# A change to a kernel

A Trainium2 kernel in Tile. Each change is traced through the code before it is run; then its result is given, and at the end why.

## The inputs

From the reference program:

~~~python
kernel_name = 'mk_recurrent_d1_jaxref_r2_9564ea'
_drawn_inputs = setup_inputs
def setup_inputs(seed: int=0):
    np.random.seed(seed)
    _w = jnp.asarray
    def _L0_attn_setup():
        import jax, jax.numpy as jnp
        import numpy as np
        D_MODEL = 1024
        N_HEADS = 16
        HEAD_DIM = D_MODEL // N_HEADS
        SCALE = HEAD_DIM ** (-0.5)
        key = jax.random.key(seed)
        ks = jax.random.split(key, 9)
        B, L, D = (4, 2048, D_MODEL)
        s = 1.0 / np.sqrt(D)
        inp = {'x': jax.random.normal(ks[0], (B, L, D), dtype=jnp.float32)}
        inp['Wq'] = jax.random.normal(ks[1], (D, D), dtype=jnp.float32) * s
        inp['bq'] = jnp.zeros((D,), dtype=jnp.float32)
        inp['Wk'] = jax.random.normal(ks[2], (D, D), dtype=jnp.float32) * s
        inp['bk'] = jnp.zeros((D,), dtype=jnp.float32)
        inp['Wv'] = jax.random.normal(ks[3], (D, D), dtype=jnp.float32) * s
        inp['bv'] = jnp.zeros((D,), dtype=jnp.float32)
        inp['Wo'] = jax.random.normal(ks[4], (D, D), dtype=jnp.float32) * s
        inp['bo'] = jnp.zeros((D,), dtype=jnp.float32)
        return inp
    _L0_attn_in = _L0_attn_setup()
    def _L0_ffn_setup():
        import jax, jax.numpy as jnp
        import numpy as np
        E = 8
        K = 2
        CAP = 256
        H = 1024
        F = 4096
        key = jax.random.key(seed)
        ks = jax.random.split(key, 6)
        inp = {'hidden_states': jax.random.normal(ks[0], (2, 512, H), jnp.float32), 'router_w': jax.random.normal(ks[1], (E, H), jnp.float32) * (0.01 / np.sqrt(H)), 'w1': jax.random.normal(ks[2], (F, H), jnp.float32) * (1.0 / np.sqrt(H)), 'b1': jax.random.normal(ks[3], (F,), jnp.float32) * 0.01, 'w2': jax.random.normal(ks[4], (H, F), jnp.float32) * (1.0 / np.sqrt(F)), 'b2': jax.random.normal(ks[5], (H,), jnp.float32) * 0.01}
        return inp
    _L0_ffn_in = _L0_ffn_setup()
    _d = {'L0_attn_x': _L0_attn_in['x'], 'L0_attn_Wq': _L0_attn_in['Wq'], 'L0_attn_bq': _L0_attn_in['bq'], 'L0_attn_Wk': _L0_attn_in['Wk'], 'L0_attn_bk': _L0_attn_in['bk'], 'L0_attn_Wv': _L0_attn_in['Wv'], 'L0_attn_bv': _L0_attn_in['bv'], 'L0_attn_Wo': _L0_attn_in['Wo'], 'L0_attn_bo': _L0_attn_in['bo'], 'L0_ffn_router_w': _L0_ffn_in['router_w'], 'L0_ffn_w1': _L0_ffn_in['w1'], 'L0_ffn_b1': _L0_ffn_in['b1'], 'L0_ffn_w2': _L0_ffn_in['w2'], 'L0_ffn_b2': _L0_ffn_in['b2']}
    _x0 = _d['L0_attn_x']
    _d['L0_attn_x'] = jax.random.normal(jax.random.fold_in(jax.random.key(seed), 1), (4, 1024, 1024), dtype=_x0.dtype)
    del _x0
    return _d
def setup_inputs(seed=0):
    import zlib
    import numpy as np
    out = dict(_drawn_inputs(seed))
    spreads = {'L0_attn_bq': (0.0, 0.432),
     'L0_attn_bk': (0.0, 0.333),
     'L0_attn_bv': (0.0, 0.1),
     'L0_attn_bo': (0.0, 2.0)}
    factors = {'L0_ffn_b1': 8.0, 'L0_ffn_b2': 8.0}
    for name, (base, spread) in spreads.items():
        noise = np.random.default_rng([zlib.crc32(name.encode()), seed]).standard_normal(out[name].shape)
        drawn = base * np.exp(spread * noise) if base else spread * noise
        out[name] = jnp.asarray(drawn.astype(out[name].dtype))
    for name, factor in factors.items():
        out[name] = (out[name] * factor).astype(out[name].dtype)
    return out
~~~

## The kernel

This version passes the check below.

~~~python
from contextlib import ExitStack
import concourse.bass as bass
import concourse.tile as tile
from concourse import bass_isa, mybir
from concourse._compat import with_exitstack
from concourse.masks import make_identity, make_upper_triangular
F32 = mybir.dt.float32
F32R = mybir.dt.float32r
BF16 = mybir.dt.bfloat16
I32 = mybir.dt.int32
AF = mybir.ActivationFunctionType
ALU = mybir.AluOpType
AX = mybir.AxisListType
PSUM = bass.MemoryType.PSUM
DRAM = bass.MemoryType.DRAM
P = 128
NT = 4096
D = 1024
NF = 4096
NE = 8
CAP = 256
NSEL = NE * CAP
HEAD = NSEL + CAP
L = 1024
BT = 512
HALF = BT // 2
NJ = BT // P
DC = D // P
NQ = 4
KC = 2
NK = DC // KC
NC = NT // P
EPS = 1e-5
AHEAD = 3
@with_exitstack
def kernel_body(
    ctx: ExitStack,
    tc: tile.TileContext,
    x: bass.AP,
    wq: bass.AP,
    wk: bass.AP,
    wv: bass.AP,
    w1: bass.AP,
    w2: bass.AP,
    wo: bass.AP,
    rw: bass.AP,
    bias: bass.AP,
    rows: bass.AP,
    out: bass.AP,
):
    nc = tc.nc
    cp = ctx.enter_context(tc.tile_pool(name="const", bufs=1))
    big = ctx.enter_context(tc.tile_pool(name="big", bufs=1))
    wp = ctx.enter_context(tc.tile_pool(name="wp", bufs=AHEAD))
    tp = ctx.enter_context(tc.tile_pool(name="tp", bufs=2))
    dp = ctx.enter_context(tc.tile_pool(name="dp", bufs=1, space=DRAM))
    mmp = ctx.enter_context(tc.tile_pool(name="mmp", bufs=4, space=PSUM))
    trp = ctx.enter_context(tc.tile_pool(name="trp", bufs=2, space=PSUM))
    kvs = dp.tile([NT, D], F32, name="kvs")
    lst = dp.tile([NT, 2], I32, name="lst")
    kp_scope = tc.tile_pool(name="kp", bufs=1)
    kp = kp_scope.__enter__()
    ident = cp.tile([P, P], F32, name="ident")
    make_identity(nc, ident)
    tri = kp.tile([P, P], BF16, name="tri")
    make_upper_triangular(nc, tri, val=1.0, diag=True)
    ones_b = kp.tile([P, P], BF16, name="ones_b")
    nc.gpsimd.memset(ones_b, 1.0)
    ones = kp.tile([P, BT], F32, name="ones")
    nc.gpsimd.memset(ones, 1.0)
    mhalf = cp.tile([P, 1], F32, name="mhalf")
    nc.gpsimd.memset(mhalf, -0.5)
    ssum = kp.tile([2 * NE, NE], F32, name="ssum")
    nc.gpsimd.tensor_tensor(
        ssum, ident[: 2 * NE, 0:NE], ident[: 2 * NE, NE : 2 * NE], ALU.add
    )
    x0 = big.tile([P, 2, NJ, D], F32, tag="hc", bufs=1, name="x0")
    for j in range(NJ):
        nc.sync.dma_start(x0[:, 0, j], x[j * P : (j + 1) * P, :])
    zero = x0[:, 1, 0]
    lg = kp.tile([P, NE, NC], F32, name="lg")
    carry = kp.tile([P, DC], F32, name="carry")
    leasti = kp.tile([P, 1], I32, name="leasti")
    def load_piece(pool, src, n):
        wr = pool.tile([P, DC, P], F32, tag="wr", name=f"wr_{n}")
        nc.sync.dma_start(wr, src)
        return wr
    def split_piece(pool, wr, n):
        ws = pool.tile([P, 2, DC, P], F32R, tag="ws", name=f"ws_{n}")
        split((ws[:, 0], ws[:, 1]), wr)
        return ws
    class Stream:
        def __init__(self, pool, ahead, srcs, name):
            self.pool, self.ahead, self.srcs, self.name = pool, ahead, srcs, name
            self.loaded, self.split, self.used = [], [], 0
        def load(self, upto):
            while len(self.loaded) < min(upto, len(self.srcs)):
                n = f"{self.name}{len(self.loaded)}"
                self.loaded.append(load_piece(self.pool, self.srcs[len(self.loaded)], n))
        def prepare(self, upto):
            while len(self.split) < min(upto, len(self.srcs)):
                j = len(self.split)
                self.load(j + 1)
                self.split.append(split_piece(self.pool, self.loaded[j], f"{self.name}{j}"))
        def next(self, ahead=None):
            i = self.used
            self.used += 1
            self.prepare(i + (ahead or self.ahead))
            self.load(i + 2 * self.ahead - 1)
            return self.split[i]
    def products(ps, ws, mv, c0=0, c1=BT):
        for k in range(DC):
            nc.tensor.matmul(ps, ws[:, 0, k], mv[:, 0, k, c0:c1], start=k == 0, stop=False)
            nc.tensor.matmul(ps, ws[:, 0, k], mv[:, 1, k, c0:c1], start=False, stop=False)
            nc.tensor.matmul(ps, ws[:, 1, k], mv[:, 0, k, c0:c1], start=False, stop=k == DC - 1)
    def row_products(ps, ws, mv, k0, j, first, last):
        cols = slice(j * P, (j + 1) * P)
        w = ws.rearrange("p h (k n) m -> p h k (n m)", k=KC)
        for k in range(KC):
            a, z = first and k == 0, last and k == KC - 1
            hi, lo = mv[:, 0, k0 + k, cols], mv[:, 1, k0 + k, cols]
            nc.tensor.matmul(ps, hi, w[:, 0, k], start=a, stop=False)
            nc.tensor.matmul(ps, hi, w[:, 1, k], start=False, stop=False)
            nc.tensor.matmul(ps, lo, w[:, 0, k], start=False, stop=z)
    def by_rows(mv, n, evacuate):
        for half in range(2):
            ps = [
                mmp.tile([P, BT], F32, tag="mm", name=f"{n}_{half}_{j}") for j in range(NJ)
            ]
            for kp in range(NK):
                ws = stream.next()
                for j in range(NJ):
                    row_products(ps[j], ws, mv, kp * KC, j, kp == 0, kp == NK - 1)
                    if kp == NK - 1:
                        evacuate(j, half, ps[j])
                step()
    def split(dst, src):
        nc.scalar.copy(dst[0], src)
        nc.vector.tensor_tensor(dst[1], src, dst[0].bitcast(F32), ALU.subtract)
    def apart(ins, group):
        tc.declare_no_dep(ins.ins, group=group, reason="rows of their own")
        tc.add_to_no_dep_group(group, ins.ins)
    tasks = []
    def put(items, at=0, every=1):
        for i, stages in enumerate(items):
            for k, stage in enumerate(stages, at + i * every):
                while len(tasks) <= k:
                    tasks.append([])
                if stage:
                    tasks[k].append(stage)
    def step():
        if tasks:
            for t in tasks.pop(0):
                t()
    def finish():
        while tasks:
            step()
    def moments(xin, n):
        st = tp.tile([P, 2, 6], F32, tag="st", name=f"st_{n}")
        for h in range(2):
            nc.vector.bn_stats(st[:, h], xin[:, h * 512 : (h + 1) * 512])
        mv = tp.tile([P, 2], F32, tag="mv", bufs=3, name=f"mv_{n}")
        nc.vector.bn_aggr(mv, st)
        ve = tp.tile([P, 1], F32, tag="ve", bufs=3, name=f"ve_{n}")
        nc.vector.tensor_scalar(ve, mv[:, 1:2], EPS, None, ALU.add)
        r = tp.tile([P, 1], F32, tag="r", bufs=3, name=f"r_{n}")
        nc.gpsimd.tensor_tensor(r, ve, mhalf, ALU.pow)
        return mv, ve, r
    def normed(xin, mv, ve, r, n):
        t = tp.tile([P, 1], F32, tag="nt", name=f"nt_{n}")
        nc.vector.scalar_tensor_tensor(t, r, r, ve, ALU.mult, ALU.mult)
        nc.vector.tensor_scalar(t, t, -0.5, 1.5, ALU.mult, ALU.add)
        nc.vector.tensor_tensor(r, r, t, ALU.mult)
        xn = tp.tile([P, D], F32, tag="xn", name=f"xn_{n}")
        nc.vector.tensor_scalar(xn, xin, mv[:, 0:1], r, ALU.subtract, ALU.mult)
        return xn
    def transposed(src, n):
        pt = trp.tile([P, DC, P], F32, tag="tr", name=f"pt_{n}")
        for k in range(DC):
            nc.tensor.transpose(pt[:, k], src[:, k * P : (k + 1) * P], ident)
        return pt
    def prep_item(load, xt, j, n, lag=0):
        t = {}
        def rows():
            t["x"], t["store"] = load()
        def stats():
            if t["store"] is not None:
                nc.sync.dma_start(t["store"], t["x"])
            t["m"] = moments(t["x"], n)
        def norm():
            t["n"] = normed(t["x"], *t["m"], n)
        def turn():
            pt = transposed(t["n"], n)
            cols = slice(j * P, (j + 1) * P)
            split((xt[:, 0, :, cols], xt[:, 1, :, cols]), pt)
        return [rows] + [None] * lag + [stats, norm, turn]
    def load_rows(b, j, store):
        xin = tp.tile([P, D], F32, tag="xin", bufs=3, name=f"xin_{b}_{j}_{store}")
        r0 = b * BT + j * P
        nc.sync.dma_start(xin, x[r0 : r0 + P, :])
        return xin, out[r0 : r0 + P, :] if store else None
    def router(xt, b, j0, j1):
        w = (j1 - j0) * P
        cols = slice(j0 * P, j1 * P)
        pl = mmp.tile([P, BT], F32, tag="mm", name=f"pl_{b}_{j0}")[:, :w]
        for k in range(DC):
            for h in range(2):
                nc.tensor.matmul(
                    pl, rws[:, k], xt[:, h, k, cols],
                    start=k == 0 and h == 0, stop=k == DC - 1 and h == 1,
                )
        lt = tp.tile([2 * NE, BT], F32, tag="t512", bufs=5, name=f"lt_{b}_{j0}")
        nc.scalar.copy(lt[:, :w], pl[: 2 * NE])
        def total():
            pr = mmp.tile([P, NJ, NE], F32, tag="mm", name=f"pr_{b}_{j0}")
            for j in range(j1 - j0):
                nc.tensor.matmul(pr[:, j], lt[:, j * P : (j + 1) * P], ssum, start=True, stop=True)
            nc.vector.tensor_copy(
                lg[:, :, b * NJ + j0 : b * NJ + j1],
                pr[:, : j1 - j0].rearrange("p j e -> p e j"),
            )
        return total
    def prep_items(xt, b, j0=0, j1=NJ, store=True):
        return [
            prep_item(lambda j=j: load_rows(b, j, store), xt, j, f"{b}_{j}") for j in range(j0, j1)
        ]
    def router_item(xt, b, j0=0, j1=NJ):
        t = {}
        def logits():
            t["total"] = router(xt, b, j0, j1)
        return [logits, lambda: t["total"]()]
    def put_block(xt, b, j0=0, j1=NJ, at=0, every=2, store=True):
        put(prep_items(xt, b, j0, j1, store), at, every)
        put([router_item(xt, b, j0, j1)], at + (j1 - j0 - 1) * every + 4)
    def elu1(ps, bcol, n, w):
        kb = tp.tile([P, BT], F32, tag="t512", bufs=5, name=f"kb_{n}")[:, :w]
        nc.scalar.activation(kb, ps, AF.Identity, bias=bcol)
        ex = tp.tile([P, BT], F32, tag="t512", bufs=5, name=f"ex_{n}")[:, :w]
        nc.vector.tensor_scalar(ex, kb, 0.0, None, ALU.min)
        nc.scalar.activation(ex, ex, AF.Exp)
        step()
        nc.vector.scalar_tensor_tensor(kb, kb, 1.0, ex, ALU.add, ALU.max)
        return kb
    stores = []
    def store_sums():
        while stores:
            stores.pop(0)()
    class Part:
        def __init__(self, xt, b, c0=0, c1=BT):
            self.xt, self.b, self.c0, self.c1 = xt, b, c0, c1
            self.w, self.r0 = c1 - c0, b * BT + c0
        def chunk(self, e):
            self.n = f"{self.b}_{self.c0}_{e}"
            self.ps = [
                mmp.tile([P, BT], F32, tag="mm", name=f"p{a}_{self.n}")[:, : self.w]
                for a in "kv"
            ]
        def products(self, i, ws, c0=0, c1=None):
            c1 = self.w if c1 is None else c1
            products(self.ps[i][:, c0:c1], ws, self.xt, self.c0 + c0, self.c0 + c1)
        def keys(self, e):
            self.ph = elu1(self.ps[0], bk[:, e : e + 1], self.n, self.w)
        def sums(self, e):
            ph, w, r0, nj = self.ph, self.w, self.r0, self.w // P
            nc.vector.scalar_tensor_tensor(
                ph, self.ps[1], bv[:, e : e + 1], ph, ALU.add, ALU.mult
            )
            ks = tp.tile([P, BT], F32, tag="t512", bufs=5, name=f"ks_{self.n}")[:, :w]
            nc.vector.tensor_tensor_scan(
                ks, ones[:, :w], ph, 0.0 if r0 % L == 0 else carry[:, e : e + 1],
                ALU.mult, ALU.add,
            )
            nc.gpsimd.tensor_copy(carry[:, e : e + 1], ks[:, w - 1 : w])
            def store(n=self.n):
                pt = trp.tile([P, DC, P], F32, tag="tr", name=f"pks_{n}")[:, :nj]
                for j in range(nj):
                    nc.tensor.transpose(pt[:, j], ks[:, j * P : (j + 1) * P], ident)
                sg = tp.tile([P, NJ, P], F32, tag="t512", bufs=5, name=f"sg_{n}")[:, :nj]
                nc.scalar.copy(sg, pt)
                nc.scalar.dma_start(
                    kvs[r0 : r0 + w, e * P : (e + 1) * P].rearrange("(j p) e -> p j e", p=P), sg
                )
            stores.append(store)
    def kv_block(parts, stream, early=[], last=False):
        for e in range(DC):
            for p in parts:
                p.chunk(e)
            done = 0
            if early and e == 0:
                done = BT // 2
                ws = [stream.next(1), stream.next(1)]
                for i in range(2):
                    parts[0].products(i, ws[i], 0, done)
                    while early:
                        early.pop(0)()
                stream.prepare(stream.used + stream.ahead - 1)
            for i in range(2):
                at_end = last and e == DC - 1 and i == 1
                w = ws[i] if done else stream.next(1 if at_end else None)
                for p in parts:
                    p.products(i, w, done)
                    if i == 0:
                        store_sums()
                        p.keys(e)
                    else:
                        p.sums(e)
                        step()
        if last:
            store_sums()
    def routing(rp, ncol):
        def t3(name, dt=F32):
            return rp.tile([P, NE, ncol], dt, name=f"{name}_{ncol}")
        def t2(name, dt=F32):
            return rp.tile([P, ncol], dt, name=f"{name}_{ncol}")
        def over_e(a):
            return a.rearrange("p e c -> p c e")
        def wide(a):
            return a.unsqueeze(1).to_broadcast([P, NE, ncol])
        w = NE * 2 * ncol
        lgs = lg[:, :, :ncol]
        ex = t3("exl")
        z = t2("z")
        tid_i = t2("tid_i", I32)
        tid = t2("tid")
        oh = rp.tile([P, NE, 2, ncol], BF16, name=f"oh_{ncol}")
        ohf = oh.rearrange("p e k c -> p (e k c)")
        keep_on = rp.tile([P, NE, 2 * ncol], F32, name=f"keep_on_{ncol}")
        rank = t3("rank")
        row = rp.tile([P, ncol, 2], I32, name=f"row_{ncol}")
        slot = t2("slot", I32)
        def constants():
            nc.gpsimd.iota(
                rank, pattern=[[-1, NE], [0, ncol]], base=NE, channel_multiplier=0,
                allow_small_or_imprecise_dtypes=True,
            )
            nc.gpsimd.iota(tid_i, pattern=[[P, ncol]], base=0, channel_multiplier=1)
            nc.gpsimd.tensor_copy(tid, tid_i)
            nc.gpsimd.memset(keep_on, 1.0)
            nc.gpsimd.memset(keep_on[:, :, 0:1], 0.0)
        def best():
            m1, mx = t2("m1"), t2("mx")
            key, lg2 = t3("key"), t3("lg2")
            for k in range(2):
                src = lgs if k == 0 else lg2
                top = m1 if k == 0 else mx
                nc.vector.tensor_reduce(top, over_e(src), AX.X, ALU.max)
                nc.vector.tensor_tensor(key, src, wide(top), ALU.is_equal)
                nc.vector.tensor_tensor(key, key, rank, ALU.mult)
                km = t2(f"km{k}")
                nc.vector.tensor_reduce(km, over_e(key), AX.X, ALU.max)
                nc.vector.tensor_tensor(oh[:, :, k], key, wide(km), ALU.is_equal)
                if k == 0:
                    nc.vector.scalar_tensor_tensor(
                        lg2, oh[:, :, 0], -3.0e38, lgs, ALU.mult, ALU.add
                    )
            nc.vector.tensor_tensor(ex, lgs, wide(m1), ALU.subtract)
            nc.scalar.activation(ex, ex, AF.Exp)
            nc.vector.tensor_reduce(z, over_e(ex), AX.X, ALU.add)
            nc.vector.reciprocal(z, z)
        sel, selb = t2("sel"), t2("selb", BF16)
        def places():
            pp = mmp.tile([P, 512], F32, tag="mm", name=f"pp_{ncol}")[:, :w]
            nc.tensor.matmul(pp, tri, ohf, start=True, stop=True)
            pa = mmp.tile([P, 512], F32, tag="mm", name=f"pa_{ncol}")[:, :w]
            nc.tensor.matmul(pa, ones_b, ohf, start=True, stop=True)
            cnt = rp.tile([P, NE], F32, name=f"cnt_{ncol}")
            nc.vector.tensor_reduce(
                cnt, pa.rearrange("p (e k c) -> p e k c", e=NE, k=2)[:, :, 0], AX.X, ALU.add
            )
            nc.vector.tensor_reduce(leasti, cnt, AX.X, ALU.min)
            inc = rp.tile([P, w], F32, name=f"inc_{ncol}")
            nc.vector.tensor_tensor_scan(
                inc, keep_on.rearrange("p e c -> p (e c)"), pa, 0.0, ALU.mult, ALU.add
            )
            nc.vector.tensor_tensor(inc, inc, pa, ALU.subtract)
            nc.vector.tensor_tensor(inc, inc, pp, ALU.add)
            nc.vector.scalar_tensor_tensor(inc, inc, float(CAP), ohf, ALU.is_le, ALU.mult)
            kept = inc.rearrange("p (e k c) -> p e k c", e=NE, k=2)
            nc.vector.tensor_reduce(sel, kept.rearrange("p e k c -> p c e k"), AX.XY, ALU.max)
            nc.vector.tensor_copy(selb, sel)
            kw = rp.tile([P, NE, 2, ncol], F32, name=f"kw_{ncol}")
            for k in range(2):
                nc.vector.tensor_tensor(kw[:, :, k], kept[:, :, k], ex, ALU.mult)
            cw = t2("cw")
            nc.vector.tensor_reduce(cw, kw.rearrange("p e k c -> p c e k"), AX.XY, ALU.add)
            nc.vector.tensor_tensor(row.bitcast(F32)[:, :, 1], cw, z, ALU.mult)
            nc.vector.tensor_copy(row[:, :, 0], tid_i)
        def slots():
            p2 = mmp.tile([P, 2, ncol], F32, tag="mm", name=f"p2_{ncol}")
            nc.tensor.matmul(p2[:, 0], tri, selb, start=True, stop=True)
            nc.tensor.matmul(p2[:, 1], ones_b, selb, start=True, stop=True)
            it, at, un = t2("it"), t2("at"), t2("un")
            nc.vector.tensor_tensor_scan(it, ones[:, :ncol], p2[:, 1], 0.0, ALU.mult, ALU.add)
            nc.vector.tensor_tensor(at, it, p2[:, 1], ALU.subtract)
            nc.vector.tensor_tensor(at, at, p2[:, 0], ALU.add)
            nc.vector.tensor_tensor(un, tid, at, ALU.subtract)
            nc.vector.tensor_scalar(un, un, it[:, ncol - 1 : ncol], None, ALU.add)
            nc.vector.scalar_tensor_tensor(at, at, -1.0, un, ALU.add, ALU.subtract)
            nc.vector.tensor_tensor(at, at, sel, ALU.mult)
            nc.vector.tensor_tensor(at, at, un, ALU.add)
            nc.vector.tensor_copy(slot, at)
        def scatters():
            for c in range(ncol):
                apart(
                    nc.gpsimd.indirect_dma_start(
                        out=lst,
                        out_offset=bass.IndirectOffsetOnAxis(ap=slot[:, c : c + 1], axis=0),
                        in_=row[:, c],
                        in_offset=None,
                    ),
                    f"lst{ncol}",
                )
        return [constants, best, places, slots, scatters]
    def new_xt(n):
        return big.tile([P, 2, DC, BT], F32R, tag="xt", bufs=2, name=f"xt_{n}")
    def new_hc(n):
        return big.tile([P, 2, DC, BT], F32R, tag="hc", bufs=1, name=f"hc_{n}")
    def new_it(s):
        return tp.tile([P, NJ, 2], I32, tag="it", name=f"it_{s}")
    def load_it(it, s):
        nc.gpsimd.dma_start(
            it, lst[s * BT : (s + 1) * BT, :].rearrange("(j p) w -> p j w", p=P)
        )
    def gather(src, idx, n, tag="xin", bufs=3):
        g = tp.tile([P, D], F32, tag=tag, bufs=bufs, name=f"g_{n}")
        nc.gpsimd.indirect_dma_start(
            out=g,
            out_offset=None,
            in_=src,
            in_offset=bass.IndirectOffsetOnAxis(ap=idx, axis=0),
        )
        return g
    def sel_prep_items(xt, it, s, n):
        return [
            prep_item(
                lambda j=j: (gather(x, it[:, j, 0:1], f"x{n}_{s}_{j}"), None), xt, j,
                f"s{n}{s}_{j}", lag=1,
            )
            for j in range(NJ)
        ]
    def kv_items(kvt, it, s):
        t = {}
        def fetch(j):
            t[j] = gather(kvs, it[:, j, 0:1], f"k_{s}_{j}")
        def turn(j):
            pt = transposed(t[j], f"k_{s}_{j}")
            nc.scalar.copy(kvt[:, :, j * P : (j + 1) * P], pt)
        return [[lambda j=j: fetch(j), None, lambda j=j: turn(j)] for j in range(NJ)]
    def kv_srcs(blocks):
        return [w[e] for _ in range(blocks) for e in range(DC) for w in (wk, wv)]
    nblk = NSEL // BT
    nhead = HEAD // BT
    chead = HEAD % BT
    srcs = kv_srcs(nhead)
    for s in range(nblk):
        for q in range(NQ):
            srcs += [w1[q * DC + f] for f in range(DC)]
            if q == NQ - 1:
                srcs += [wq[e] for e in range(DC)]
            srcs += [w2[q, half, kp] for half in range(2) for kp in range(NK)]
        srcs += [wo[0, half, kp] for half in range(2) for kp in range(NK)]
    stream = Stream(wp, AHEAD, srcs, "w")
    stream.load(2)
    bs = cp.tile([P, 3 * DC + NF // P], F32, name="bs")
    nc.sync.dma_start(bs, bias)
    bq, bk, bv = (bs[:, i * DC : (i + 1) * DC] for i in range(3))
    b1 = bs[:, 3 * DC :]
    rw_raw = kp.tile([P, DC, NE], F32, name="rw_raw")
    nc.sync.dma_start(rw_raw, rw)
    rws = kp.tile([P, DC, P], F32R, name="rws")
    nc.gpsimd.memset(rws.bitcast(F32), 0.0)
    nc.gpsimd.memset(zero, 0.0)
    def store_x0():
        for j in range(NJ):
            nc.sync.dma_start(out[j * P : (j + 1) * P, :], x0[:, 0, j])
    def fill_out(r0):
        nc.scalar.dma_start(out[r0 : r0 + P, :], x[r0 : r0 + P, :])
    def fill_kvs(r0):
        nc.scalar.dma_start(kvs[r0 : r0 + P, :], zero)
    order = {mybir.EngineType.PE, mybir.EngineType.DVE, mybir.EngineType.Activation}
    with tc.manual_schedule(engines=order), tc.tile_pool(name="rp", bufs=1) as rp:
        xt = new_xt("0")
        first = [
            prep_item(lambda j=j: (x0[:, 0, j], None), xt, j, f"0_{j}") for j in range(NJ)
        ]
        for rows_in, *_ in first:
            rows_in()
        _, stats, norm, turn = zip(*first)
        for f in (stats[0], stats[1], norm[0], norm[1], stats[2], turn[0]):
            f()
        stream.prepare(1)
        for f in (turn[1], stats[3], norm[2], norm[3]):
            f()
        stream.prepare(2)
        def router_weights():
            split((rws[:, :, 0:NE], rws[:, :, NE : 2 * NE]), rw_raw)
        xh = xs = it = None
        for b in range(nhead):
            if b < nhead - 1:
                nxt = new_xt(f"{b + 1}")
                put_block(nxt, b + 1)
            if b == 0:
                put([[router_weights], router_item(xt, 0)])
                put([[store_x0]])
                put([[lambda r0=r0: fill_kvs(r0)] for r0 in range(HEAD, NT, P)])
            if b == 1:
                put([[lambda r0=r0: fill_out(r0)] for r0 in range(HEAD, NT, P)])
            if b == nhead - 2:
                xh = new_hc("h")
                put_block(xh, nhead, 0, chead // P, at=8)
            parts = [Part(xt, b)]
            if b == nhead - 1:
                parts.append(Part(xh, nhead, 0, chead))
                put([[f] for f in routing(rp, HEAD // P)], every=2)
                it = new_it(0)
                xs = new_xt("s0")
                put([[lambda: load_it(it, 0)]], at=14)
                put(sel_prep_items(xs, it, 0, "a"), at=14, every=4)
            kv_block(parts, stream, list(turn[2:]) if b == 0 else [], b == nhead - 1)
            if b < nhead - 1:
                xt = nxt
        finish()
    least = nc.values_load(leasti[0:1, 0:1], min_val=0, max_val=NT)
    with tc.If(least < CAP):
        with tc.tile_pool(name="gp", bufs=2) as gp:
            more = Stream(gp, 2, kv_srcs(NT // BT - nhead), "g")
            for b in range(nhead, NT // BT):
                c0 = chead if b == nhead else 0
                put_block(xh, b, c0 // P, NJ, every=1, store=False)
                finish()
                kv_block([Part(xh, b, c0)], more)
            store_sums()
        with tc.tile_pool(name="rg", bufs=1) as rg:
            for f in routing(rg, NC):
                f()
        load_it(it, 0)
        put(sel_prep_items(xs, it, 0, "b"))
        finish()
    xt = xs
    kp_scope.__exit__(None, None, None)
    sp = ctx.enter_context(tc.tile_pool(name="sp", bufs=1))
    b2, bo = (sp.tile([P, D], F32, name=n) for n in ("b2", "bo"))
    for i, t in enumerate((b2, bo)):
        nc.gpsimd.dma_start(t, rows[i : i + 1, :].broadcast_to([P, D]))
    for s in range(nblk):
        kvt = sp.tile([P, DC, BT], F32, tag="kvt", name=f"kvt_{s}")
        put(kv_items(kvt, it, s))
        y = sp.tile([P, NJ, D], F32, tag="y", name=f"y_{s}")
        for q in range(NQ):
            h = new_hc(f"{s}_{q}")
            for f in range(DC):
                fc = q * DC + f
                ps = mmp.tile([P, BT], F32, tag="mm", name=f"p1_{s}_{fc}")
                products(ps, stream.next(), xt)
                ge = tp.tile([P, BT], F32, tag="t512", bufs=5, name=f"ge_{s}_{fc}")
                nc.scalar.activation(ge, ps, AF.Gelu, bias=b1[:, fc : fc + 1])
                nc.vector.tensor_copy(h[:, 0, f], ge)
                nc.vector.tensor_tensor(h[:, 1, f], ge, h[:, 0, f].bitcast(F32), ALU.subtract)
                step()
            if q == NQ - 1:
                ct = new_xt(f"c{s}")
                for e in range(DC):
                    ps = mmp.tile([P, BT], F32, tag="mm", name=f"pq_{s}_{e}")
                    products(ps, stream.next(), xt)
                    ph = elu1(ps, bq[:, e : e + 1], f"q{s}_{e}", BT)
                    cx = kvt[:, e]
                    nc.vector.scalar_tensor_tensor(
                        cx, ph, (D // 16) ** -0.5, cx, ALU.mult, ALU.mult
                    )
                    nc.vector.tensor_copy(ct[:, 0, e], cx)
                    nc.vector.tensor_tensor(
                        ct[:, 1, e], cx, ct[:, 0, e].bitcast(F32), ALU.subtract
                    )
                if s + 1 < nblk:
                    it_n = new_it(s + 1)
                    load_it(it_n, s + 1)
                    xt_n = new_xt(f"s{s + 1}")
                    put(sel_prep_items(xt_n, it_n, s + 1, "a"))
            def add(j, half, ps, q=q, y=y, it=it):
                o = slice(half * BT, (half + 1) * BT)
                yj = y[:, j, o]
                nc.vector.tensor_tensor(yj, ps, b2[:, o] if q == 0 else yj, ALU.add)
                if q == NQ - 1:
                    c = it.bitcast(F32)[:, j, 1:2]
                    nc.scalar.activation(yj, yj, AF.Silu, scale=c)
            by_rows(h, f"p2_{s}_{q}", add)
        finish()
        xr = {}
        def fetch(j, it=it, xr=xr):
            tag, bufs = ("xin", 3) if j < NJ - 1 else ("xn", 2)
            xr[j] = gather(x, it[:, j, 0:1], f"r_{s}_{j}", tag, bufs)
        def base(j, y=y, xr=xr):
            for half in range(2):
                o = slice(half * BT, (half + 1) * BT)
                t = tp.tile([P, BT], F32, tag="t512", bufs=5, name=f"u_{s}_{j}_{half}")
                nc.vector.tensor_tensor(t, bo[:, o], y[:, j, o], ALU.mult)
                nc.vector.tensor_tensor(xr[j][:, o], xr[j][:, o], t, ALU.add)
        for j in range(NJ):
            put([[lambda j=j: fetch(j)]])
            put([[lambda j=j: base(j)]], at=1 + j // 2)
        def end(j, half, ps, it=it, y=y, xr=xr):
            o = slice(half * BT, (half + 1) * BT)
            yj, xj = y[:, j, o], xr[j][:, o]
            t = tp.tile([P, BT], F32, tag="t512", bufs=5, name=f"t_{s}_{j}_{half}")
            nc.vector.tensor_tensor(t, ps, yj, ALU.mult)
            nc.vector.tensor_tensor(xj, xj, t, ALU.add)
            if half:
                apart(
                    nc.gpsimd.indirect_dma_start(
                        out=out,
                        out_offset=bass.IndirectOffsetOnAxis(ap=it[:, j, 0:1], axis=0),
                        in_=xr[j],
                        in_offset=None,
                    ),
                    "out",
                )
        by_rows(ct, f"po_{s}", end)
        if s + 1 < nblk:
            it, xt = it_n, xt_n
_INS = ["x", "wq", "wk", "wv", "w1", "w2", "wo", "rw", "bias", "rows"]
def _laid_out(**a):
    import numpy as np
    def pieces(w):
        o, i = w.shape
        return np.ascontiguousarray(
            w.reshape(o // P, P, i // P, P).transpose(0, 3, 2, 1)
        )
    def columns(b):
        return b.reshape(-1, P).T
    def row_pieces(w):
        o, i = w.shape
        w = w.T.reshape(i // D, NK, KC, P, 2, D // 2)
        return np.ascontiguousarray(w.transpose(0, 4, 1, 3, 2, 5)).reshape(
            i // D, 2, NK, P, DC, P
        )
    return {
        "x": np.ascontiguousarray(a["L0_attn_x"].reshape(NT, D)),
        "wq": pieces(a["L0_attn_Wq"]),
        "wk": pieces(a["L0_attn_Wk"]),
        "wv": pieces(a["L0_attn_Wv"]),
        "w1": pieces(a["L0_ffn_w1"]),
        "w2": row_pieces(a["L0_ffn_w2"]),
        "wo": row_pieces(a["L0_attn_Wo"]),
        "rw": np.ascontiguousarray(
            a["L0_ffn_router_w"].reshape(NE, DC, P).transpose(2, 1, 0)
        ),
        "bias": np.ascontiguousarray(
            np.concatenate(
                [columns(a[n]) for n in ("L0_attn_bq", "L0_attn_bk", "L0_attn_bv", "L0_ffn_b1")],
                axis=1,
            )
        ),
        "rows": np.stack([a["L0_ffn_b2"], a["L0_attn_bo"]]),
    }
def kernel(**inputs):
    import numpy as np
    import concourse.bacc as bacc
    from concourse.bass_utils import run_bass_kernel_spmd
    arrays = _laid_out(**{k: np.asarray(v) for k, v in inputs.items()})
    nc = bacc.Bacc("TRN2", target_bir_lowering=False, num_devices=1)
    args = [
        nc.dram_tensor(f"in_{n}", arrays[n].shape, mybir.dt.from_np(arrays[n].dtype), kind="ExternalInput").ap()
        for n in _INS
    ]
    out = nc.dram_tensor("out_0", (NT, D), F32, kind="ExternalOutput").ap()
    with tile.TileContext(nc) as tc:
        kernel_body(tc, *args, out)
    r = run_bass_kernel_spmd(nc, [{f"in_{n}": arrays[n] for n in _INS}], core_ids=[0])
    return r.results[0]["out_0"].reshape(NT // L, L, D)
~~~

## The check

Each version is built for the chip and then run in the instruction-level simulator with its race detector on. The run must end, and the outputs must be finite and agree with the reference within bounds. A version can fail by a data race, a semaphore race, a deadlock, NaN or inf, wrong values, a read of memory that it has not written, or a refusal by the build. The simulator fills memory that was never written with NaN and refuses most reads of bytes that still belong to an earlier tile. Tile gives a tile its slot at its first write; tiles of one tag take their slots in the order in which the code first writes them, while other ready work may be reordered; a deadlock over slots is found when the kernel is built.

## Change 1, to the kernel above

~~~diff
--- before.py
+++ after.py
@@ -260,12 +260,15 @@
             products(self.ps[i][:, c0:c1], ws, self.xt, self.c0 + c0, self.c0 + c1)
         def keys(self, e):
             self.ph = elu1(self.ps[0], bk[:, e : e + 1], self.n, self.w)
-        def sums(self, e):
+        def sums(self, e, end=False):
             ph, w, r0, nj = self.ph, self.w, self.r0, self.w // P
             nc.vector.scalar_tensor_tensor(
                 ph, self.ps[1], bv[:, e : e + 1], ph, ALU.add, ALU.mult
             )
-            ks = tp.tile([P, BT], F32, tag="t512", bufs=5, name=f"ks_{self.n}")[:, :w]
+            if end:
+                ks = tp.tile([P, w], F32, tag="ke", bufs=1, name=f"ks_{self.n}")
+            else:
+                ks = tp.tile([P, BT], F32, tag="t512", bufs=5, name=f"ks_{self.n}")[:, :w]
             nc.vector.tensor_tensor_scan(
                 ks, ones[:, :w], ph, 0.0 if r0 % L == 0 else carry[:, e : e + 1],
                 ALU.mult, ALU.add,
@@ -303,10 +306,10 @@
                         store_sums()
                         p.keys(e)
                     else:
-                        p.sums(e)
+                        if at_end and p is parts[-1]:
+                            store_sums()
+                        p.sums(e, at_end and p is parts[-1])
                         step()
-        if last:
-            store_sums()
     def routing(rp, ncol):
         def t3(name, dt=F32):
             return rp.tile([P, NE, ncol], dt, name=f"{name}_{ncol}")
@@ -521,6 +524,7 @@
                 xt = nxt
         finish()
     least = nc.values_load(leasti[0:1, 0:1], min_val=0, max_val=NT)
+    kept, stores = stores, []
     with tc.If(least < CAP):
         with tc.tile_pool(name="gp", bufs=2) as gp:
             more = Stream(gp, 2, kv_srcs(NT // BT - nhead), "g")
@@ -537,6 +541,7 @@
         put(sel_prep_items(xs, it, 0, "b"))
         finish()
     xt = xs
+    stores = kept
     kp_scope.__exit__(None, None, None)
     sp = ctx.enter_context(tc.tile_pool(name="sp", bufs=1))
     b2, bo = (sp.tile([P, D], F32, name=n) for n in ("b2", "bo"))
@@ -544,7 +549,7 @@
         nc.gpsimd.dma_start(t, rows[i : i + 1, :].broadcast_to([P, D]))
     for s in range(nblk):
         kvt = sp.tile([P, DC, BT], F32, tag="kvt", name=f"kvt_{s}")
-        put(kv_items(kvt, it, s))
+        put(kv_items(kvt, it, s), at=1)
         y = sp.tile([P, NJ, D], F32, tag="y", name=f"y_{s}")
         for q in range(NQ):
             h = new_hc(f"{s}_{q}")
@@ -552,6 +557,7 @@
                 fc = q * DC + f
                 ps = mmp.tile([P, BT], F32, tag="mm", name=f"p1_{s}_{fc}")
                 products(ps, stream.next(), xt)
+                store_sums()
                 ge = tp.tile([P, BT], F32, tag="t512", bufs=5, name=f"ge_{s}_{fc}")
                 nc.scalar.activation(ge, ps, AF.Gelu, bias=b1[:, fc : fc + 1])
                 nc.vector.tensor_copy(h[:, 0, f], ge)
~~~

### Trace

1. Hunks in order.
 - `sums(self, e, end=False)`: with `end`, `ks` becomes `tp.tile([P, w], F32, tag="ke", bufs=1)` instead of a `t512` slot.
 - `kv_block`: at the last trip, `store_sums()` runs before the last part's `sums`; the closing `if last: store_sums()` is gone.
 - `kept, stores = stores, []` before the `If`, and `stores = kept` after it.
 - `put(kv_items(kvt, it, s), at=1)`: every gather of `kvs` and its transposes move one step later.
 - `store_sums()` after the products of each w1 chunk; touches tags `tr`, `t512` and DRAM `kvs`.

2. Shape of `ke`. HEAD = 2048 + 256 = 2304, so `nhead` = 4 and `chead` = 256. At b = 3 the parts are `Part(xt, 3)` with w = 512 and `Part(xh, 4, 0, 256)` with w = 256. `ke` is therefore [128, 256] F32, 1024 bytes per partition. The scan reads `ones[:, :256]` and `ph` of width 256 and writes all 256 columns. The carry copy reads column 255. The store transposes j = 0 and 1, columns 0–255. All reads lie in written bytes.

3. Which stores remain? At e = 7, i = 0, `store_sums()` drains both e = 6 entries. At i = 1, part 0 appends s0 and calls `step()`. Part 1 then issues its products, `store_sums()` runs s0, and `p.sums(e, True)` appends s1. For blocks 0 to 2 `last` is False, so `at_end` is False and their leftovers drain in the next block's e = 0, i = 0. Exactly one entry, s1 for rows 2048–2303 and columns 896–1023, leaves the region.

4. Can the new place of s0 deadlock under the manual order? PE order is: part 0 products, the task of that step, part 1 products, s0 transposes. DVE order is: part 0's multiply and scan, then part 1's multiply. s0 needs only part 0's scan, which precedes on DVE. Part 1's products need `mm` banks taken by `chunk(7)`, before all of this. The task at that step is index 30 (four steps per chunk, 28 before e = 7): the turn of gathered row tile j = 3, placed at 14 + 12 + 4. It takes one of two `tr` slots and is evacuated by `split` in code before s0's copy. No edge goes backwards.

5. `t512` slots at e = 7: kb0, ex0, kb1, ex1, ks0 fill five, then sg0. ex0 and ex1 end at the `ALU.max` operations, which precede `sums` on DVE. The sg0 copy on ScalarE thus waits for work already ahead of it. Moving the last `ks` to `ke` lowers the demand. `ke` has one tile ever, so nothing waits for its slot; in the `If` branch `end` stays False and `ks` is `t512`.

6. Python names. `store_sums` and `sums` read `stores` from `kernel_body`'s scope, so rebinding there is seen by both. Inside the `If`, four `kv_block` calls fill and drain the new list, and `store_sums()` empties it. `kept` in `places` is that function's own local. `stores = kept` then brings back the list holding s1. With separate lists, s1 is not emitted inside the conditional body, where it would be skipped whenever `least < CAP` is false. That trap is closed by `kept, stores = stores, []`.

7. Does s1's operand survive the `If` and `kp_scope.__exit__`? s1 reads `ks` (pool `tp`) and `ident` (`cp`), and writes `pt` (`trp`), `sg` (`tp`) and `kvs` (`dp`). None is in `kp`. `carry` and `ones` are in `kp`, but the operations using them were issued in `sums`. In the branch, block 4 starts at c0 = 256, r0 = 2304, and 2304 % 1024 = 256, so it reads `carry`, written by the GpSimd copy in part 1's `sums`, not by the store. Nothing inside the branch reads `kvs`: its gathers take `x`, and its stores go to rows from 2304 on.

8. Is a row of `kvs` gathered before s1 writes it? For s = 0, `finish()` has left `tasks` empty. With `at=1`, `tasks[0]` is an empty list and `fetch(0)` sits in `tasks[1]`. The f = 0 trip emits products, then `store_sums()` with s1, then `step()` popping the empty list. The f = 1 trip's `step()` emits `fetch(0)`, which reads DRAM tile `kvs`. The write precedes the read in code, and Tile tracks the read-after-write on that tile. The Trainium skill's page on DMA says queue order does not order such a pair and a wait on the completion semaphore is needed; the tracked dependency supplies that wait. The old `at=0` would have left s1 before the fetch too, as `store_sums()` precedes `step()`; the shift adds a trip of distance.

9. Slots after the `If`. Order of first writes on `tr`: s1's `pt`, then the kv transposes. On `t512`: sg of s1, then `ge_0_0`. The f = 0 products precede s1 and need an `mm` bank, free once the earlier work is done; `ge` follows sg on ScalarE, and sg depends on PE transposes that need only `ks`. No circle. The `xin` sequence is unchanged: the kv turns now end at index 6, within the 8 steps of the w1 chunks of q = 0, long before `kvt` is read at q = 3. For s > 0 `stores` is empty and earlier tasks are gone: the `po` steps number 8 against indices up to 2, and `finish()` ran before them.

10. Space, tightest in the last phase, small tiles at 32-byte padding. `cp` 512 + 32 + 224 = 768. `big` 3 × 32768 = 98304. `wp` 3 × (4096 + 8192) = 36864. `tp` 12288 + 8192 + 10240 + 544 = 31264, plus 1024 = 32288. `sp` 8192 + 16384 + 16384 = 40960. Total 209184 against about 212,800, so about 3,600 bytes remain. Padding the 17 small tiles to 128 bytes adds under 2 KiB and still fits. In the branch: 168224 + about 8 KiB of `kp` + 24 KiB of `gp` is about 196 KiB. PSUM stays at 4 + 2 × 2 = 8 banks.

11. Operands and engines. VectorE scans into SBUF, PE transposes F32 from SBUF with `ident`, ScalarE copies PSUM to SBUF and issues the DMA from SBUF. PSUM is never touched by GpSimd or by DMA. Outside the manual schedule these may be reordered, but each is tied by tile dependencies: scan to transpose, transpose to copy, copy to DMA.

12. Weighing. No fault was followed to a failure. The riskiest new access is the late write of `kvs` rows 2048–2303 by s1 against `fetch(0)`; the `store_sums()` placed before the first `step()` closes it, with `at=1` behind. Second is the list swap around the `If`, closed by `stores = kept`. The remaining risk is space and unprinted builder behaviour for a tile kept over the `If`, though `it` and `xs` cross it likewise. The forecast is a pass.

Verdict before the run: it passes the check (chance of passing: 89 in 100).

### Result

The version passed the check.

## Why change 1 passed

A near version deadlocked:

~~~text
DeadlockException: Deadlock detected!
Tile ws_w67_7456 (needed by I-7457, InstTensorCopy from kernel.py::138) is waiting for a slot of tag 'ws' of pool 'wp' (bufs=3); all of that tag's slots are held by ws_w64_3946, ws_w65_7405, ws_w66_7408.
Tile xn_4_2_4145 (needed by I-4124, BassTileConditionalBlock from kernel.py::529) is waiting for a slot of tag 'xn' of pool 'tp' (bufs=2); only 1 of that tag's slots is held (by ks_end_4040), but this control-flow block can't start until as many are free as its body uses.
[cut]
~~~

From that version to this one:

~~~diff
--- before.py
+++ after.py
@@ -261,11 +261,11 @@
         def keys(self, e):
             self.ph = elu1(self.ps[0], bk[:, e : e + 1], self.n, self.w)
-        def sums(self, e, kept=()):
+        def sums(self, e, end=False):
             ph, w, r0, nj = self.ph, self.w, self.r0, self.w // P
             nc.vector.scalar_tensor_tensor(
                 ph, self.ps[1], bv[:, e : e + 1], ph, ALU.add, ALU.mult
             )
-            if kept:
-                ks = kept.pop(0)
+            if end:
+                ks = tp.tile([P, w], F32, tag="ke", bufs=1, name=f"ks_{self.n}")
             else:
                 ks = tp.tile([P, BT], F32, tag="t512", bufs=5, name=f"ks_{self.n}")[:, :w]
@@ -300,7 +300,4 @@
             for i in range(2):
                 at_end = last and e == DC - 1 and i == 1
-                if at_end:
-                    room = tp.tile([P, D], F32, tag="xn", name="ks_end")
-                    kept = [room[:, :BT], room[:, BT : BT + parts[1].w]]
                 w = ws[i] if done else stream.next(1 if at_end else None)
                 for p in parts:
@@ -310,5 +307,7 @@
                         p.keys(e)
                     else:
-                        p.sums(e, kept if at_end else ())
+                        if at_end and p is parts[-1]:
+                            store_sums()
+                        p.sums(e, at_end and p is parts[-1])
                         step()
     def routing(rp, ncol):
~~~

The weak place is the one `ks` tile that outlives `tc.If(least < CAP)`: its store is emitted after the block, and its transposes first write a `tr` tile, which comes in tag order after the body's `tr` tiles, so its slot is held until then.

The near version put it in `room = tp.tile([P, D], F32, tag="xn", name="ks_end")`. The body also writes `xn` tiles, through `put_block` and `normed`. Its message gives the rule, to be read for tiles that the body newly writes: a control-flow block can't start until as many slots of a tag are free as its body uses for new tiles. `ks_end_4040` held one of `xn`'s two, and `BassTileConditionalBlock` I-4124 waited for it. The reader that would free it comes after the block. The `ws` line naming I-7457 is likely a consequence: `ws_w64_3946` to `ws_w66_7408` are the first w1 pieces, used only after the block.

Here `tag="ke", bufs=1` gives a tag the body never writes: its `kv_block` leaves `last` False, so `end` is False and its sums take `t512`. The added `store_sums()` before the last `p.sums` drains part 0's sum, which sits in `t512`, before the block. Without it that tile would cross the block too, and the body uses `t512`; likely the same deadlock, not run. `kept, stores = stores, []` keeps the crossing store out of the conditional body.

On a chip. No chip run of this version is shown, and a pass in the simulator leaves that open.

The trace in hindsight. The forecast was right. Step 5 was nearest: one `ke` tile, and `ks` in the branch back in `t512`. It did not know that the block reserves slots before starting, so its closing of the deadlock is partial.

Step 4 is false in "`mm` banks taken by `chunk(7)`": a slot is taken at the first write, so part 1's value bank is taken by its own products at `i == 1`. No deadlock follows.

Step 12 guessed at builder behaviour, saying `it` and `xs` "cross it likewise". They are safe because the body writes no new `it` or `xt` tile. The run settles that doubt and the space total; step 10's 209184 recounts correctly.

To carry over. When a change keeps a Tile tile alive across a conditional block, list the tags that the block's body writes: the held tile must not take a slot of a tag whose slots the body needs free.
